# A change to a kernel

A Trainium2 kernel in raw Bass. Each change is traced through the code before it is run; then its result is given, and at the end why.

## The inputs

From the reference program:

~~~python
kernel_name = 'mk_vit_tower_d1_tok_img768_r4_6ebbcb'
~~~

The reference program's inputs, by name, type and shape:

~~~text
x: float32 [32, 3, 96, 96]
L0_tok_W: float32 [192, 768]
L0_tok_b: float32 [192]
L0_attn_w_norm1: float32 [192]
L0_attn_W_in: float32 [384, 192]
L0_attn_W_gate: float32 [384, 192]
L0_attn_W_xproj: float32 [128, 384]
L0_attn_W_dt: float32 [384, 96]
L0_attn_b_dt: float32 [384]
L0_attn_A_log: float32 [384, 16]
L0_attn_D_skip: float32 [384]
L0_attn_W_out: float32 [192, 384]
L0_attn_w_ffn_norm: float32 [192]
L0_attn_W_up: float32 [512, 192]
L0_attn_W_gate_ffn: float32 [512, 192]
L0_attn_W_down: float32 [192, 512]
L0_ffn_scale: float32 [192]
L0_ffn_gate_w: float32 [16, 192]
L0_ffn_gate_b: float32 [16]
L0_ffn_w1: float32 [16, 192, 384]
L0_ffn_b1: float32 [16, 384]
L0_ffn_w2: float32 [16, 192, 192]
L0_ffn_b2: float32 [16, 192]
~~~

## The kernel

This version passes the check below. Parts that the changes do not touch are left out, as marked.

~~~python
from contextlib import ExitStack
import numpy as np
import concourse.bass as bass
import concourse.mybir as mybir
F32 = mybir.dt.float32
F32R = mybir.dt.float32r
ALU = mybir.AluOpType
ACT = mybir.ActivationFunctionType
AX = mybir.AxisListType
P = 128
IMAGES, TOKENS_PER_IMAGE = 32, 36
CHUNK_IMAGES = 8
CHUNKS = IMAGES // CHUNK_IMAGES
T = CHUNK_IMAGES * TOKENS_PER_IMAGE
PATCH_DIM, HIDDEN, INNER, STATES, DT_RANK, FFN_DIM = 768, 192, 384, 16, 96, 512
REST = HIDDEN - P
EXPERTS, TOP_K, EXPERT_DIM = 16, 4, 192
KP = PATCH_DIM // P
NJ = INNER // P
NF = FFN_DIM // P
D8 = P // STATES
GROUPS_PER_BLOCK = P // D8
PAIRS = EXPERTS // 2
UNITS = 3 * PAIRS
PAIR_COLS = 6 * P
STEPS_PER_BLOCK = STATES // 2
SCAN_STEPS = NJ * STEPS_PER_BLOCK
HALVES = 2 * SCAN_STEPS
A_SLOTS, STATE_SLOTS, READ_SLOTS = 4, 3, 3
RT = T // 3
LIMIT, ALPHA = 7.0, 1.702
HID_TILES = 12
PAD_LOGIT = -3.0e38
MIX_ROWS = 32 + EXPERTS
DOWNS = 3 * (UNITS // 2)
LOG1P = ((-2.3294668197631836, 0.4346165060997009), (1.0091787576675415, 1.1116931438446045),
         (-1.430558443069458, 2.7158021926879883), (-0.08503787219524384, 3.2738332748413086))
LOG1P_SCALE = 0.005126102039759846
FACTORS = len(LOG1P)
POLY_STEPS = FACTORS + 1
ROOT_STEPS = 2
class Signal:
    def __init__(self, semaphore, per_chunk, unit=1):
        self.sem, self.per_chunk, self.unit = semaphore, per_chunk, unit
    def at(self, chunk, k):
        return (chunk * self.per_chunk + k) * self.unit
def after_first(chunk):
    return not isinstance(chunk, int)
def schedule():
# ... lines 50 to 77 left out
    out, half, scaled, downs, after_scan = [], 0, -1, 0, False
# ... lines 79 to 85 left out
        for _ in range(min(len(pieces), len(pieces) if last else PIECES_BEFORE.get(s, 0))):
# ... lines 87 to 94 left out
        for _ in range(DOWNS if last else DOWNS_BEFORE.get(s, 0)):
# ... lines 96 to 106 left out
PIECES_BEFORE = {("embed", 0): 1, ("center", 0): 1, ("variance", 0): 4, ("scale", 0): 2, ("inproj", 0): 2,
# ... lines 108 to 112 left out
DOWNS_BEFORE = {("collect", i): 1 for i in range(1, 22)}
SPLIT_BEFORE = [("inproj", 1), ("inproj", 2), ("xproj", 0), *(("decay", 2 * n + 2) for n in range(10)),
                ("variance2", 0), ("ffn", 0), ("ffn", 1)]
def vit_tower(nc, patches, embed_w, in_w, in_w_rest, xproj_w, dt_w, out_w, ffn_w, ffn_w_rest,
# ... lines 117 to 119 left out
    ORDER = schedule()
    with ExitStack() as ctx:
        def sb(name, shape, dt=F32):
            return ctx.enter_context(nc.sbuf_tensor(name, shape, dt))
        def signal(name, per_chunk, unit=1):
            return Signal(ctx.enter_context(nc.semaphore(name)), per_chunk, unit)
# ... lines 126 to 135 left out
        w_router_rest = sb("w_router_rest", [P, EXPERTS])
        b_router = sb("b_router", [RT, EXPERTS])
        w2 = sb("w2", [P, UNITS, HIDDEN])
        b2 = sb("b2", [P, 2 * P])
        vec = sb("vec", [P, vectors.shape[1]])
        decay = sb("decay", [P, NJ, STATES])
        decay_rows = sb("decay_rows", [NJ * GROUPS_PER_BLOCK, P])
        pick_unit = sb("pick_unit", [P, UNITS, P], F32R)
        pick_state = sb("pick_state", [P, 2, P], F32R)
        mean_ones = sb("mean_ones", [P, P])
        mean_rest = sb("mean_rest", [P, P])
        ident = sb("ident", [P, P])
        ones = sb("ones", [RT, P])
        after_wait = sb("after_wait", [RT, 1])
        at, first = {}, 0
# ... lines 151 to 154 left out
        def col(name, k):
            return vec[:, at[name] + k:at[name] + k + 1]
# ... lines 157 to 180 left out
        read = sb("read", [P, READ_SLOTS, 2 * T])
# ... lines 182 to 188 left out
        top8 = sb("top8", [RT, 3, 8])
        top4 = sb("top4", [RT, 3, 8])
        route = sb("route", [RT, 3, EXPERTS])
        chosen = sb("chosen", [RT, 3, EXPERTS])
        route_sum = sb("route_sum", [RT, 2, 3])
        mix_w = sb("mix_w", [P, T])
        mix_parts = sb("mix_parts", [P, T], F32R)
        HALF = PAIR_COLS // 2
        w1 = sb("w1", [P, 2, 3, PAIR_COLS], F32R)
        scratch = sb("scratch", [P, 9 * T])
        w1_raw = scratch[:, 0:3 * 2 * HALF].rearrange("p (b a n) -> p b a n", b=3, a=2)
        def piece(n):
            return scratch[:, n * T:(n + 1) * T]
        l_raw, g_tanh, g_act, glu = (piece(0), piece(1)), piece(2), piece(3), piece(4)
        g_min, l_clip = (piece(5), piece(6)), (piece(7), piece(8))
        hid = sb("hid", [P, HID_TILES, T])
        result = sb("result", [P, 2, T])
        pa = ctx.enter_context(nc.psum_tensor("pa", [P, 3, 512], F32))
        pb = ctx.enter_context(nc.psum_tensor("pb", [P, 5, 512], F32))
        GATE, LINEAR, WEIGHT, SUM, SUM_REST = range(5)
        w1_store = nc.dram_tensor("w1_store", [PAIRS, P, 3, PAIR_COLS], F32).ap()
        first_tiles = [signal(f"first_tiles{n}", 0) for n in range(KP // 2)]
        load_embed = signal("load_embed", 0)
        load_ssm = signal("load_ssm", 0)
        decay_turned = signal("decay_turned", 0)
        load_decay = signal("load_decay", 0)
        load_late = signal("load_late", 0)
        constants = signal("constants", 0)
        rows_zeroed = signal("rows_zeroed", 0)
        in_halved = signal("in_halved", 0)
        bias_raised = signal("bias_raised", 0)
        picks_rounded = signal("picks_rounded", 0)
# ... lines 221 to 273 left out
        t_low_ready = signal("t_low_ready", 1)
        pe_logits = signal("pe_logits", 1)
        route_steps = signal("route_steps", 10)
        route_exp = signal("route_exp", 1)
        pe_mix = signal("pe_mix", 1)
        mix_copied = signal("mix_copied", 1)
        mix_high = signal("mix_high", 1)
        mix_low = signal("mix_low", 1)
        w1_in = [signal(f"w1_in{k}", PAIRS // 2, 16) for k in range(2)]
        pe_gate = signal("pe_gate", UNITS)
        pe_linear = signal("pe_linear", UNITS)
        pe_weight = signal("pe_weight", UNITS)
        linear_copied = signal("linear_copied", UNITS)
        gate_min = signal("gate_min", UNITS)
        linear_clip = signal("linear_clip", UNITS)
        g_tanh_ready = signal("g_tanh_ready", UNITS)
        gate_act = signal("gate_act", UNITS)
        glu_ready = signal("glu_ready", UNITS)
        hid_ready = signal("hid_ready", UNITS)
        pe_hid = signal("pe_hid", UNITS // 2)
# ... lines 294 to 296 left out
        def run(engine, steps):
            for phase, step, i in ORDER:
                if phase == "A" and step in steps:
                    steps[step](0, i)
                elif phase == "prologue" and step in steps:
                    steps[step](i)
            with engine.Fori(1, CHUNKS) as c:
                for phase, step, i in ORDER:
                    name = step if phase == "A" else "experts_" + step
                    if phase != "prologue" and name in steps:
                        steps[name](c if phase == "A" else c - 1, i)
            for phase, step, i in ORDER:
                if phase == "B" and "experts_" + step in steps:
                    steps["experts_" + step](CHUNKS - 1, i)
        raw_decay = result[:, 1, 0:NJ * GROUPS_PER_BLOCK]
        raw_state = result[0:64, 0, 0:2 * P].rearrange("p (k n) -> p k n", k=2)
        raw_unit = hid[0:MIX_ROWS, :, :].rearrange("p a t -> p (a t)")[:, 0:UNITS * P]\
            .rearrange("p (n m) -> p n m", n=UNITS)
        def scan_half(g):
            j, n = divmod(g, STATES)
            return j, n, pa[:, g % 2, 0:T], a_bar[:, g % A_SLOTS, :]
        def state_half(g):
            return state[:, g // 2 % STATE_SLOTS, g % 2 * T:(g % 2 + 1) * T]
        def over_images(ap):
            return ap.rearrange("p (n l) -> p n l", n=CHUNK_IMAGES)[:, :, 1:TOKENS_PER_IMAGE]
        def c_pair(i):
            n = 2 * i % STATES
            return c_all[:, n:n + 2, :].rearrange("p k t -> p (k t)")
        def twice(ap):
            return ap.unsqueeze(1).to_broadcast([P, 2, T])
        EMBED_LOADS = ((vec[:, :], vectors), (mean_ones[:, :], ones_mean),
                       (ident[:, :], identity), (raw_decay, decay_log))
        SSM_LOADS = ((w_in[:, :, :], in_w), (w_in_rest[0:REST, :, :], in_w_rest),
                     (w_xproj[:, :, :], xproj_w), (raw_state, state_pick),
                     (w_dt[:, :], dt_w))
        LATE_LOADS = ((w_out[:, :, :], out_w), (w_ffn[:, :, :], ffn_w), (w_ffn_rest[0:REST, :, :], ffn_w_rest),
                      (w_down[:, :, :], ffn_down), (w_router[:, :], router_w),
                      (w_router_rest[0:REST, :], router_w_rest),
                      (b_router[:, :], router_b.to_broadcast([RT, EXPERTS])),
                      (w2[:, :, :], expert_w2), (b2[0:EXPERTS, 0:HIDDEN], expert_b2),
                      (raw_unit, unit_pick))
        @block.sync
        def _(sp):
            def load_raw(n):
                e, half = divmod(n, 2)
                sp.dma_start(w1_raw[:, n % 3, :, :], expert_w1[e][:, :, half * HALF:(half + 1) * HALF])\
                    .then_inc(w1_raw_in[n % 3].sem, 16)
            def split_w1(n):
                if n >= 3:
                    sp.wait_ge(w1_low_done.sem, 2 * (n - 2))
                if n >= 4 and n % 2 == 0:
                    e = n // 2 - 2
                    sp.dma_start(w1_store[e], w1[:, e % 2, :, :].bitcast(F32)).then_inc(w1_stored[e % 2].sem, 16)
                if n >= 3:
                    load_raw(n)
                if n == 2 * PAIRS - 1:
                    for e in (PAIRS - 2, PAIRS - 1):
                        sp.wait_ge(w1_low_done.sem, 2 * (2 * e + 2))
                        sp.dma_start(w1_store[e], w1[:, e % 2, :, :].bitcast(F32))\
                            .then_inc(w1_stored[e % 2].sem, 16)
                    for k in range(2):
                        sp.wait_ge(w1_stored[k].sem, 16 * PAIRS // 2)
                    for k in range(2):
                        sp.dma_start(w1[:, k, :, :].bitcast(F32), w1_store[k]).then_inc(w1_in[k].sem, 16)
            def center(c, _):
                sp.wait_ge(pe_embed.sem, pe_embed.at(c, 2))
                sp.dma_start(x_patch[:, :, :], patches[c]).then_inc(patches_in.sem, 16)
            def experts_linear(c, un):
                e = un // 3
                in_loop = after_first(c)
                if un % 3 == 2 and (e + 2 < PAIRS or in_loop):
                    sp.wait_ge(pe_linear.sem, pe_linear.at(c, un + 1))
                    sp.dma_start(w1[:, e % 2, :, :].bitcast(F32), w1_store[(e + 2) % PAIRS])\
                        .then_inc(w1_in[e % 2].sem, 16)
            def experts_finish(c, _):
                sp.wait_ge(result_part.sem, result_part.at(c, 1))
                sp.dma_start(out_main[c], result[:, 0, :]).then_inc(stored.sem, 16)
                sp.wait_ge(result_part.sem, result_part.at(c, 3))
                sp.dma_start(out_rest[c], result[0:REST, 1, :]).then_inc(stored.sem, 16)
            for n in range(KP // 2):
                k = slice(2 * n, 2 * n + 2)
                sp.dma_start(w_embed[:, k, :], embed_w[:, k, :]).then_inc(first_tiles[n].sem, 16)
                sp.dma_start(x_patch[:, k, :], patches[CHUNKS - 1][:, k, :]).then_inc(first_tiles[n].sem, 16)
            for dst, src in EMBED_LOADS:
                sp.dma_start(dst, src).then_inc(load_embed.sem, 16)
            for dst, src in SSM_LOADS:
                sp.dma_start(dst, src).then_inc(load_ssm.sem, 16)
            for n in range(3):
                load_raw(n)
            sp.wait_ge(decay_exp.sem, 1)
            for j in range(NJ):
                sp.dma_start(decay[:, j, :], decay_rows[P // D8 * j:P // D8 * (j + 1), :]
                             .rearrange("a (b n) -> a b n", n=STATES)).then_inc(load_decay.sem, 16)
            sp.wait_ge(constants.sem, 1)
            for dst, src in LATE_LOADS:
                sp.dma_start(dst, src).then_inc(load_late.sem, 16)
            run(sp, {"split_w1": split_w1, "center": center,
                     "experts_linear": experts_linear, "experts_finish": experts_finish})
            sp.wait_ge(patches_in.sem, 16 * CHUNKS)
            sp.wait_ge(stored.sem, 2 * 16 * CHUNKS)
        @block.tensor
        def _(pe):
            def mm(out, lhsT, rhs, start, stop):
                return nc.tensor.matmul(out, lhsT, rhs, start=start, stop=stop)
            def embed(c, _):
# ... lines 402 to 412 left out
            def feature_mean(bank, x, done):
                mm(pa[:, bank, 0:T], mean_ones[:, :], x[:, 0, :], True, False)
                mm(pa[:, bank, 0:T], mean_rest[:, :], x[:, 1, :], False, True).then_inc(done.sem, 1)
# ... lines 416 to 424 left out
            def token_means(bank):
                for i in range(3):
                    o = pa[0:RT, bank, i:i + 1]
                    mm(o, squares[:, 0, RT * i:RT * (i + 1)], mean_ones[:, 0:1], True, False)
                    last = mm(o, squares[:, 1, RT * i:RT * (i + 1)], mean_rest[:, 0:1], False, True)
                last.then_inc(pe_var.sem, 1)
            def spread_roots(c, n, banks):
                pe.wait_ge(root_steps.sem, root_steps.at(c, ROOT_STEPS * n))
                for k, bank in enumerate(banks):
                    last = mm(pa[:, bank, 0:T], ones[0:RT, :],
                              diag[:, 3 * k:3 * k + 3, :].rearrange("p i t -> p (i t)"), True, True)
                last.then_inc(pe_root.sem, 1)
            def variance(c, _):
                pe.wait_ge(squared.sem, squared.at(c, 1))
                token_means(2)
            def scale(c, _):
                if not after_first(c):
                    pe.wait_ge(decay_exp.sem, 1)
                spread_roots(c, 1, (0, 1))
# ... lines 444 to 471 left out
            def spread(bank, which, n):
                pick = pick_state[:, which, n:n + 1].to_broadcast([P, P])
                return mm(pa[:, bank, 0:T], pick, bc_parts[:, :], True, True)
# ... lines 475 to 503 left out
            def outproj(c, _):
                if not after_first(c):
                    pe.wait_ge(load_late.sem, 16 * len(LATE_LOADS))
                pe.wait_ge(y_ready.sem, y_ready.at(c, NJ))
                for m in range(2):
                    for j in range(NJ):
                        last = mm(pa[:, m, 0:T], w_out[:, j, m * P:(m + 1) * P], y[:, j, :], j == 0, j == NJ - 1)
                last.then_inc(pe_out.sem, 1)
            def variance2(c, _):
                pe.wait_ge(squared.sem, squared.at(c, 2))
                token_means(2)
            def scale2(c, _):
                spread_roots(c, 2, (0,))
# ... lines 517 to 535 left out
            def center3(c, _):
                pe.wait_ge(h1_ready.sem, h1_ready.at(c, 1))
                feature_mean(0, h0, pe_mean)
            def variance3(c, _):
                pe.wait_ge(squared.sem, squared.at(c, 3))
                token_means(1)
            def scale3(c, _):
                if not after_first(c):
                    pe.wait_ge(picks_rounded.sem, 2)
                    pe.wait_ge(bias_raised.sem, 1)
                spread_roots(c, 3, (0, 2))
            def experts_topk(c, _):
                pe.wait_ge(t_ready.sem, t_ready.at(c, 2))
                for i in range(3):
                    o = pb[0:RT, GATE, EXPERTS * i:EXPERTS * (i + 1)]
                    mm(o, t_in[:, 0, RT * i:RT * (i + 1)], w_router[:, :], True, False)
                    last = mm(o, t_in[:, 1, RT * i:RT * (i + 1)], w_router_rest[:, :], False, True)
                last.then_inc(pe_logits.sem, 1)
            def experts_weights(c, _):
                pe.wait_ge(route_steps.sem, route_steps.at(c, 10))
                for i in range(3):
                    last = nc.tensor.transpose(pb[0:EXPERTS, LINEAR, RT * i:RT * (i + 1)], route[:, i, :],
                                               ident[0:RT, 0:RT])
                last.then_inc(pe_mix.sem, 1)
            def experts_start(c, _):
                if not after_first(c):
                    pe.wait_ge(constants.sem, 1)
                pe.wait_ge(mix_copied.sem, mix_copied.at(c, 1))
                pe.wait_ge(mix_high.sem, mix_high.at(c, 1))
                pe.wait_ge(mix_low.sem, mix_low.at(c, 1))
                pe.wait_ge(t_high_ready.sem, t_high_ready.at(c, 1))
                pe.wait_ge(t_low_ready.sem, t_low_ready.at(c, 1))
                mm(pb[:, SUM, 0:T], b2[:, 0:P], mix_w[:, :], True, False)
                mm(pb[:, SUM_REST, 0:T], b2[:, P:2 * P], mix_w[:, :], True, False)
            def experts_up(bank, e, first):
                cols = slice(first, first + P)
                o = pb[:, bank, 0:T]
                w = w1[:, e % 2, :, cols]
                mm(o, w[:, 0, :], t_high[:, 0, :], True, False)
                mm(o, w[:, 1, :], t_high[:, 0, :], False, False)
                mm(o, w[:, 0, :], t_low[:, 0, :], False, False)
                mm(o, w[:, 2, :], t_high[:, 1, :], False, False)
                return mm(o, w[:, 2, :], t_low[:, 1, :], False, True)
            def experts_gate(c, un):
                e, k = divmod(un, 3)
                if k == 0:
                    pe.wait_ge(w1_in[e % 2].sem, w1_in[e % 2].at(c, e // 2 + 1))
                if un:
                    pe.wait_ge(gate_min.sem, gate_min.at(c, un))
                experts_up(GATE, e, 2 * k * P).then_inc(pe_gate.sem, 1)
            def experts_linear(c, un):
                e, k = divmod(un, 3)
                if un:
                    pe.wait_ge(linear_copied.sem, linear_copied.at(c, un))
                experts_up(LINEAR, e, (2 * k + 1) * P).then_inc(pe_linear.sem, 1)
            def experts_scale(c, un):
                if un:
                    pe.wait_ge(hid_ready.sem, hid_ready.at(c, un))
                mm(pb[:, WEIGHT, 0:T], pick_unit[:, un, :], mix_parts[:, :], True, True).then_inc(pe_weight.sem, 1)
            def experts_down(c, n):
                pair, part = divmod(n, 3)
                first = 2 * pair
                if part == 0:
                    pe.wait_ge(hid_ready.sem, hid_ready.at(c, first + 2))
                if part < 2:
                    un = first + part
                    mm(pb[:, SUM, 0:T], w2[:, un, 0:P], hid[:, un % HID_TILES, :], False, un == UNITS - 1)
                else:
                    for k in range(2):
                        last = mm(pb[k * REST:(k + 1) * REST, SUM_REST, 0:T], w2[:, first + k, P:HIDDEN],
                                  hid[:, (first + k) % HID_TILES, :], False, pair == UNITS // 2 - 1)
                    last.then_inc(pe_hid.sem, 1)
            run(pe, {
                "embed": embed, "center": center, "variance": variance, "scale": scale, "inproj": inproj,
                "xproj": xproj, "delta": delta, "broadcast": broadcast, "fill": fill, "collect": collect, "outproj": outproj, "variance2": variance2, "scale2": scale2,
                "ffn": ffn_up, "down": down, "center3": center3, "variance3": variance3, "scale3": scale3,
                "experts_topk": experts_topk, "experts_weights": experts_weights,
                "experts_start": experts_start, "experts_gate": experts_gate,
                "experts_linear": experts_linear, "experts_scale": experts_scale,
                "experts_down": experts_down})
        @block.scalar
        def _(act):
            def activate(out, in_, func, **kw):
                return nc.scalar.activation(out, in_, func, **kw)
            def embed(c, _):
                if after_first(c):
# ... lines 622 to 626 left out
            def center(c, _):
                act.wait_ge(is_centered.sem, is_centered.at(c, 1))
                activate(squares[:, :, :], centered[:, :, :], ACT.Square).then_inc(squared.sem, 1)
                if not after_first(c):
                    act.wait_ge(decay_turned.sem, 1)
                    activate(decay_rows[:, :], pa[0:NJ * GROUPS_PER_BLOCK, 0, 0:P], ACT.Exp).then_inc(decay_exp.sem, 1)
            def inproj(c, j):
                act.wait_ge(pe_in.sem, pe_in.at(c, 2 * j + 2))
# ... lines 635 to 665 left out
            def log1p(c, j):
                if j == 0:
                    act.wait_ge(v_abs.sem, v_abs.at(c, NJ))
                    activate(sp_exp[:, 1:NJ, :], sp_exp[:, 1:NJ, :], ACT.Exp, scale=-1.0).then_inc(exp_ready.sem, 1)
            def decay_step(c, i):
                if not after_first(c) and i == 0:
                    act.wait_ge(constants.sem, 1)
# ... lines 673 to 675 left out
                for g in (2 * i, 2 * i + 1):
                    j, n, _, a = scan_half(g)
                    if g >= A_SLOTS:
                        act.wait_ge(scanned.sem, scanned.at(c, g - A_SLOTS + 1))
                    activate(over_images(a), over_images(dt[:, j, :]), ACT.Exp, scale=decay[:, j, n:n + 1])\
                        .then_inc(decayed.sem, 1)
            def outproj(c, _):
                if not after_first(c):
                    act.wait_ge(load_late.sem, 16 * len(LATE_LOADS))
                    act.wait_ge(rows_zeroed.sem, 1)
                    activate(pick_unit[0:MIX_ROWS, :, :], raw_unit, ACT.Copy).then_inc(picks_rounded.sem, 1)
            def split_w1(n):
                e, half = divmod(n, 2)
                cols = slice(half * HALF, (half + 1) * HALF)
                act.wait_ge(w1_raw_in[n % 3].sem, 16 * (n // 3 + 1))
                if e >= 2:
                    act.wait_ge(w1_stored[e % 2].sem, 16 * (e // 2))
                activate(w1[:, e % 2, 0, cols], w1_raw[:, n % 3, 0, :], ACT.Copy)
                activate(w1[:, e % 2, 2, cols], w1_raw[:, n % 3, 1, :], ACT.Copy).then_inc(w1_high_done.sem, 1)
            def variance2(c, _):
                act.wait_ge(y1_ready.sem, y1_ready.at(c, 2))
                activate(squares[:, :, :], y1[:, :, :], ACT.Square).then_inc(squared.sem, 1)
            def ffn_gate_tanh(c, k):
                act.wait_ge(pe_ffn.sem, pe_ffn.at(c, 2 * k + 1))
# ... lines 700 to 703 left out
            def center3(c, _):
                act.wait_ge(is_centered.sem, is_centered.at(c, 2))
                activate(squares[:, :, :], centered[:, :, :], ACT.Square).then_inc(squared.sem, 1)
            def scale3(c, _):
                if after_first(c):
                    act.wait_ge(pe_linear.sem, pe_linear.at(c - 1, UNITS))
                act.wait_ge(t_ready.sem, t_ready.at(c, 2))
                activate(t_high[:, :, :], t_in[:, :, :], ACT.Copy).then_inc(t_high_ready.sem, 1)
                if after_first(c):
                    act.wait_ge(stored.sem, stored.at(c - 1, 2))
            def experts_topk(c, _):
                act.wait_ge(route_steps.sem, route_steps.at(c, 6))
                activate(route[:, :, :], route[:, :, :], ACT.Exp).then_inc(route_exp.sem, 1)
            def experts_weights(c, _):
                act.wait_ge(pe_mix.sem, pe_mix.at(c, 1))
                activate(mix_w[0:EXPERTS, :], pb[0:EXPERTS, LINEAR, 0:T], ACT.Copy).then_inc(mix_copied.sem, 1)
                act.wait_ge(mix_copied.sem, mix_copied.at(c, 1))
                activate(mix_parts[0:EXPERTS, :], mix_w[0:EXPERTS, :], ACT.Copy).then_inc(mix_high.sem, 1)
            def experts_linear(c, un):
                act.wait_ge(pe_linear.sem, pe_linear.at(c, un + 1))
                if un >= 2:
                    act.wait_ge(linear_clip.sem, linear_clip.at(c, un - 1))
                activate(l_raw[un % 2], pb[:, LINEAR, 0:T], ACT.Identity, bias=col("b1_linear", un))\
                    .then_inc(linear_copied.sem, 1)
            def experts_mix(c, un):
                act.wait_ge(gate_min.sem, gate_min.at(c, un + 1))
                if un:
                    act.wait_ge(gate_act.sem, gate_act.at(c, un))
                activate(g_tanh, g_min[un % 2], ACT.Tanh, scale=ALPHA / 2).then_inc(g_tanh_ready.sem, 1)
            act.wait_ge(load_embed.sem, 16 * len(EMBED_LOADS))
            run(act, {
                "embed": embed, "center": center, "inproj": inproj, "xproj": xproj, "delta": delta,
                "broadcast": broadcast, "square": square, "log1p": log1p,
                "split_w1": split_w1, "decay": decay_step, "outproj": outproj,
                "variance2": variance2, "ffn": ffn_gate_tanh, "center3": center3, "scale3": scale3,
                "experts_topk": experts_topk,
                "experts_weights": experts_weights, "experts_linear": experts_linear,
                "experts_mix": experts_mix})
        @block.vector
        def _(dve):
# ... lines 744 to 759 left out
            def variance(c, _):
                roots(c, 1, 2, 1e-5, 1e-6)
# ... lines 762 to 827 left out
            def outproj(c, _):
                dve.wait_ge(pe_out.sem, pe_out.at(c, 1))
                dve.tensor_tensor(y1[:, :, :], y1[:, :, :], pa[:, 0:2, 0:T], ALU.add).then_inc(y1_ready.sem, 1)
            def variance2(c, _):
                roots(c, 2, 2, 1e-6, 0.0)
# ... lines 833 to 858 left out
            def variance3(c, _):
                roots(c, 3, 1, 1e-5, 1e-5)
            def scale3(c, _):
                dve.wait_ge(pe_root.sem, pe_root.at(c, 3))
                for m in range(2):
                    dve.scalar_tensor_tensor(t_in[:, m, :], centered[:, m, :], col("norm3", m),
                                             pa[:, 2, 0:T], ALU.mult, ALU.mult).then_inc(t_ready.sem, 1)
                dve.tensor_tensor(base[:, :, :], centered[:, :, :], twice(pa[:, 0, 0:T]), ALU.mult)\
                    .then_inc(base_ready.sem, 1)
                dve.wait_ge(t_high_ready.sem, t_high_ready.at(c, 1))
                dve.wait_ge(t_ready.sem, t_ready.at(c, 2))
                dve.tensor_tensor(t_low[:, :, :], t_in[:, :, :], t_high[:, :, :].bitcast(F32), ALU.subtract)\
                    .then_inc(t_low_ready.sem, 1)
            def experts_topk(c, _):
                E = EXPERTS
                dve.wait_ge(pe_logits.sem, pe_logits.at(c, 1))
                if not after_first(c):
                    dve.wait_ge(load_late.sem, 16 * len(LATE_LOADS))
                dve.tensor_tensor(logits[:, :, 0:E], pb[0:RT, GATE, 0:3 * E].rearrange("p (i e) -> p i e", i=3),
                                  b_router[:, :].unsqueeze(1).to_broadcast([RT, 3, E]), ALU.add)\
                    .then_inc(route_steps.sem, 1)
                dve.wait_ge(route_steps.sem, route_steps.at(c, 1))
                dve.memset(after_wait[:, :], 0.0)
                for i in range(3):
                    last = dve.max(top8[:, i, :], logits[:, i, 0:E])
                last.then_inc(route_steps.sem, 1)
                dve.wait_ge(route_steps.sem, route_steps.at(c, 2))
                dve.tensor_copy(top4[:, :, 0:TOP_K], top8[:, :, 0:TOP_K]).then_inc(route_steps.sem, 1)
                dve.wait_ge(route_steps.sem, route_steps.at(c, 3))
                dve.memset(after_wait[:, :], 0.0)
                for i in range(3):
                    last = dve.match_replace(replaced[:, i, :], top4[:, i, :], logits[:, i, :], -PAD_LOGIT)
                last.then_inc(route_steps.sem, 1)
                dve.wait_ge(route_steps.sem, route_steps.at(c, 4))
                dve.tensor_tensor(chosen[:, :, :], replaced[:, :, 0:E], logits[:, :, 0:E], ALU.not_equal)\
                    .then_inc(route_steps.sem, 1)
                dve.tensor_tensor(route[:, :, :], logits[:, :, 0:E],
                                  top8[:, :, 0:1].to_broadcast([RT, 3, E]), ALU.subtract)\
                    .then_inc(route_steps.sem, 1)
                dve.wait_ge(route_steps.sem, route_steps.at(c, 5))
                dve.wait_ge(route_exp.sem, route_exp.at(c, 1))
                dve.tensor_tensor(route[:, :, :], route[:, :, :], chosen[:, :, :], ALU.mult)\
                    .then_inc(route_steps.sem, 1)
                dve.wait_ge(route_steps.sem, route_steps.at(c, 7))
                dve.reduce_sum(route_sum[:, 0, :], route[:, :, :], AX.X).then_inc(route_steps.sem, 1)
                dve.wait_ge(route_steps.sem, route_steps.at(c, 8))
                dve.reciprocal(route_sum[:, 1, :], route_sum[:, 0, :]).then_inc(route_steps.sem, 1)
                dve.wait_ge(route_steps.sem, route_steps.at(c, 9))
                dve.tensor_tensor(route[:, :, :], route[:, :, :],
                                  route_sum[:, 1, :].unsqueeze(2).to_broadcast([RT, 3, E]), ALU.mult)\
                    .then_inc(route_steps.sem, 1)
            def experts_weights(c, _):
                dve.wait_ge(mix_high.sem, mix_high.at(c, 1))
                dve.tensor_tensor(mix_parts[32:32 + EXPERTS, :], mix_w[0:EXPERTS, :], mix_parts[0:EXPERTS, :].bitcast(F32),
                                  ALU.subtract).then_inc(mix_low.sem, 1)
            def experts_gate(c, un):
                dve.wait_ge(pe_gate.sem, pe_gate.at(c, un + 1))
                if un >= 2:
                    dve.wait_ge(gate_act.sem, gate_act.at(c, un - 1))
                dve.tensor_scalar(g_min[un % 2], pb[:, GATE, 0:T], col("b1_gate", un), LIMIT, ALU.add, ALU.min)\
                    .then_inc(gate_min.sem, 1)
            def experts_linear(c, un):
                dve.wait_ge(linear_copied.sem, linear_copied.at(c, un + 1))
                if un >= 2:
                    dve.wait_ge(glu_ready.sem, glu_ready.at(c, un - 1))
                dve.tensor_scalar(l_clip[un % 2], l_raw[un % 2], 1.0 + LIMIT, 1.0 - LIMIT, ALU.min, ALU.max)\
                    .then_inc(linear_clip.sem, 1)
            def experts_mix(c, un):
                dve.wait_ge(g_tanh_ready.sem, g_tanh_ready.at(c, un + 1))
                if un:
                    dve.wait_ge(glu_ready.sem, glu_ready.at(c, un))
                dve.scalar_tensor_tensor(g_act, g_tanh, 1.0, g_min[un % 2], ALU.add, ALU.mult)\
                    .then_inc(gate_act.sem, 1)
            def experts_scale(c, un):
                dve.wait_ge(glu_ready.sem, glu_ready.at(c, un + 1))
                dve.wait_ge(pe_weight.sem, pe_weight.at(c, un + 1))
                if un >= HID_TILES:
                    dve.wait_ge(pe_hid.sem, pe_hid.at(c, (un - HID_TILES) // 2 + 1))
                dve.tensor_tensor(hid[:, un % HID_TILES, :], glu, pb[:, WEIGHT, 0:T], ALU.mult)\
                    .then_inc(hid_ready.sem, 1)
            def experts_finish(c, _):
                dve.wait_ge(base_ready.sem, base_ready.at(c, 2))
                dve.wait_ge(pe_hid.sem, pe_hid.at(c, UNITS // 2))
                dve.tensor_tensor(result[:, 0, :], base[:, 0, :], pb[:, SUM, 0:T], ALU.add)\
                    .then_inc(result_part.sem, 1)
                dve.tensor_tensor(result[0:REST, 1, :], base[0:REST, 1, :], pb[0:REST, SUM_REST, 0:T], ALU.add)\
                    .then_inc(result_part.sem, 1)
                dve.wait_ge(result_part.sem, result_part.at(c, 2))
                dve.tensor_tensor(result[0:REST, 1, :], result[0:REST, 1, :], pb[REST:P, SUM_REST, 0:T], ALU.add)\
                    .then_inc(result_part.sem, 1)
            dve.memset(mean_rest[0:REST, :], 1 / HIDDEN)
            dve.memset(mean_rest[REST:P, :], 0.0)
            dve.memset(w_in_rest[REST:P, :, :], 0.0)
            dve.memset(pick_state[64:P, :, :].bitcast(F32), 0.0)
            dve.memset(w_ffn_rest[REST:P, :, :], 0.0)
            dve.memset(w_router_rest[REST:P, :], 0.0)
            dve.memset(pick_unit[32:64, :, :].bitcast(F32), 0.0)
            dve.memset(pick_unit[64:P, :, :].bitcast(F32), 0.0).then_inc(rows_zeroed.sem, 1)
            dve.wait_ge(load_embed.sem, 16 * len(EMBED_LOADS))
            dve.wait_ge(constants.sem, 1)
            run(dve, {
                "center": center, "variance": variance, "scale": scale, "inproj": inproj, "xproj": xproj,
                "delta": delta, "log1p": log1p, "fill": fill, "advance": advance,
                "read": read_states, "collect": collect, "outproj": outproj, "variance2": variance2,
                "scale2": scale2, "ffn": ffn_product, "down": down, "center3": center3,
                "variance3": variance3, "scale3": scale3, "experts_topk": experts_topk,
                "experts_weights": experts_weights, "experts_gate": experts_gate,
                "experts_linear": experts_linear, "experts_mix": experts_mix,
                "experts_scale": experts_scale, "experts_finish": experts_finish})
        @block.gpsimd
        def _(pool):
            def take_roots(c, n):
                pool.wait_ge(root_steps.sem, root_steps.at(c, ROOT_STEPS * (n - 1) + 1))
                pool.tensor_tensor(root[:, 1, :], root[:, 0, :], minus_half[:, :], ALU.pow)\
                    .then_inc(root_taken.sem, 1)
            def scale(c, _):
                if not after_first(c):
                    pool.wait_ge(load_decay.sem, 16 * NJ)
                    pool.tensor_scalar(decay[:, :, :], decay[:, :, :], -1.0, None, ALU.mult)\
                        .then_inc(decay_ready.sem, 1)
                    pool.tensor_scalar(pick_state[0:64, :, :], raw_state, 1.0, None, ALU.mult)\
                        .then_inc(picks_rounded.sem, 1)
            def split_w1(n):
                e, half = divmod(n, 2)
                cols = slice(half * HALF, (half + 1) * HALF)
                pool.wait_ge(w1_high_done.sem, n + 1)
                pool.tensor_tensor(w1[:, e % 2, 1, cols], w1_raw[:, n % 3, 0, :],
                                   w1[:, e % 2, 0, cols].bitcast(F32), ALU.subtract).then_inc(w1_low_done.sem, 1)
                pool.wait_ge(w1_low_done.sem, 2 * n + 1)
                low = w1[REST:P, e % 2, 2, cols]
                pool.tensor_tensor(low, w1_raw[REST:P, n % 3, 1, :], low.bitcast(F32), ALU.subtract)\
                    .then_inc(w1_low_done.sem, 1)
                pool.wait_ge(w1_low_done.sem, 2 * n + 2)
            def drive_u(c, j):
                pool.wait_ge(poly.sem, poly.at(c, POLY_STEPS * (j + 1)))
                pool.tensor_tensor(u[:, j, :], dt[:, j, :], z[:, j, :], ALU.mult).then_inc(u_ready.sem, 1)
            def outproj(c, _):
                if not after_first(c):
                    pool.wait_ge(load_late.sem, 16 * len(LATE_LOADS))
                    linear = vec[:, at["b1_linear"]:at["b1_linear"] + UNITS]
                    pool.tensor_scalar(linear, linear, 1.0, None, ALU.add).then_inc(bias_raised.sem, 1)
            def read_states(c, i):
# ... lines 1001 to 1007 left out
                pool.tensor_tensor(read[:, i % READ_SLOTS, :], state[:, i % STATE_SLOTS, :], c_pair(i), ALU.mult)\
                    .then_inc(read_out.sem, 1)
            def scale3(c, _):
                pool.wait_ge(base_ready.sem, base_ready.at(c, 1))
                pool.tensor_tensor(base[:, :, :], base[:, :, :], h0[:, :, :], ALU.add).then_inc(base_ready.sem, 1)
            def experts_mix(c, un):
                pool.wait_ge(gate_act.sem, gate_act.at(c, un + 1))
                pool.wait_ge(linear_clip.sem, linear_clip.at(c, un + 1))
                if un:
                    pool.wait_ge(hid_ready.sem, hid_ready.at(c, un))
                pool.tensor_tensor(glu, g_act, l_clip[un % 2], ALU.mult).then_inc(glu_ready.sem, 1)
            pool.memset(ones[:, :], 1.0)
            pool.memset(minus_half[:, :], -0.5)
            for k, (shift, _) in enumerate(LOG1P):
                pool.memset(shifts[:, k:k + 1], shift)
            pool.memset(a_bar[:, :, :], 0.0)
            pool.memset(bc_parts[:, :].bitcast(F32), 0.0)
            pool.memset(mix_parts[:, :].bitcast(F32), 0.0)
            pool.memset(mix_w[:, :], 0.0)
            pool.memset(b2[:, :], 0.0)
            pool.memset(logits[:, :, EXPERTS:EXPERTS + 4], PAD_LOGIT)
            pool.memset(top4[:, :, TOP_K:8], PAD_LOGIT).then_inc(constants.sem, 1)
            pool.wait_ge(constants.sem, 1)
            pool.wait_ge(load_ssm.sem, 16 * len(SSM_LOADS))
            pool.tensor_scalar(w_in[:, 0, :], w_in[:, 0, :], 0.5, None, ALU.mult)
            pool.tensor_scalar(w_in_rest[0:REST, 0, :], w_in_rest[0:REST, 0, :], 0.5, None, ALU.mult)\
                .then_inc(in_halved.sem, 1)
            run(pool, {
                "scale": scale, "variance": lambda c, _: take_roots(c, 1),
                "variance2": lambda c, _: take_roots(c, 2), "variance3": lambda c, _: take_roots(c, 3),
                "split_w1": split_w1, "drive_u": drive_u, "read": read_states, "outproj": outproj, "scale3": scale3, "experts_mix": experts_mix})
def _twice(w):
    return np.concatenate([w, w[..., P:HIDDEN]], axis=-1)
def _tiles(w, n):
    return w.reshape(n, P, -1).transpose(1, 0, 2)
def _picks():
    unit = np.zeros((MIX_ROWS, UNITS, P), np.float32)
# ... lines 1045 to 1049 left out
        for un in range(UNITS):
# ... lines 1051 to 1060 left out
def _layout(i):
# ... lines 1062 to 1076 left out
    w1, b1, w2 = i["L0_ffn_w1"], i["L0_ffn_b1"][:, None], i["L0_ffn_w2"]
    I = EXPERT_DIM
# ... lines 1079 to 1085 left out
    w2 = w2.reshape(PAIRS, 2, I, HIDDEN)
    w2 = np.concatenate([w2[:, :, :P], w2[:, :, P:].reshape(PAIRS, 1, P, HIDDEN)], axis=1)
# ... lines 1088 to 1097 left out
def kernel(**inputs):
# ... lines 1099 to 1102 left out
    for name, a in _layout({k: np.asarray(v) for k, v in inputs.items()}).items():
        a = np.ascontiguousarray(a)
        arrays[name] = a
        args[name] = nc.dram_tensor(name, a.shape, mybir.dt.from_np(a.dtype), kind="ExternalInput").ap()
    args["out_main"] = nc.dram_tensor("out_main", (CHUNKS, P, T), F32, kind="ExternalOutput").ap()
    args["out_rest"] = nc.dram_tensor("out_rest", (CHUNKS, REST, T), F32, kind="ExternalOutput").ap()
# ... lines 1109 to 1113 left out
~~~

## The check

Each version is built for the chip and then run in the instruction-level simulator with its race detector on. The run must end, and the outputs must be finite and agree with the reference within bounds. A version can fail by a data race, a semaphore race, a deadlock, NaN or inf, wrong values, a read of memory that it has not written, or a refusal by the build. The simulator fills memory that was never written with NaN and refuses most reads of bytes that still belong to an earlier tile.

## Change 1, to the kernel above

~~~diff
--- before.py
+++ after.py
@@ -30,6 +30,7 @@
 RT = T // 3
 LIMIT, ALPHA = 7.0, 1.702
 HID_TILES = 12
+ROUTE_SLOTS = 4
 PAD_LOGIT = -3.0e38
 MIX_ROWS = 32 + EXPERTS
 DOWNS = 3 * (UNITS // 2)
@@ -140,7 +141,6 @@
         vec = sb("vec", [P, vectors.shape[1]])
         decay = sb("decay", [P, NJ, STATES])
         decay_rows = sb("decay_rows", [NJ * GROUPS_PER_BLOCK, P])
-        pick_unit = sb("pick_unit", [P, UNITS, P], F32R)
         pick_state = sb("pick_state", [P, 2, P], F32R)
         mean_ones = sb("mean_ones", [P, P])
         mean_rest = sb("mean_rest", [P, P])
@@ -192,7 +192,8 @@
         chosen = sb("chosen", [RT, 3, EXPERTS])
         route_sum = sb("route_sum", [RT, 2, 3])
         mix_w = sb("mix_w", [P, T])
-        mix_parts = sb("mix_parts", [P, T], F32R)
+        mix_half = sb("mix_half", [EXPERTS, T])
+        route_rows = sb("route_rows", [P, ROUTE_SLOTS, T])
         HALF = PAIR_COLS // 2
         w1 = sb("w1", [P, 2, 3, PAIR_COLS], F32R)
         scratch = sb("scratch", [P, 9 * T])
@@ -204,8 +205,9 @@
         hid = sb("hid", [P, HID_TILES, T])
         result = sb("result", [P, 2, T])
         pa = ctx.enter_context(nc.psum_tensor("pa", [P, 3, 512], F32))
-        pb = ctx.enter_context(nc.psum_tensor("pb", [P, 5, 512], F32))
-        GATE, LINEAR, WEIGHT, SUM, SUM_REST = range(5)
+        pb = ctx.enter_context(nc.psum_tensor("pb", [P, 4, 512], F32))
+        GATE, LINEAR, SUM, SUM_REST = range(4)
+        mix_rows = nc.dram_tensor("mix_rows", [EXPERTS, T], F32).ap()
         w1_store = nc.dram_tensor("w1_store", [PAIRS, P, 3, PAIR_COLS], F32).ap()
         first_tiles = [signal(f"first_tiles{n}", 0) for n in range(KP // 2)]
         load_embed = signal("load_embed", 0)
@@ -277,12 +279,12 @@
         route_exp = signal("route_exp", 1)
         pe_mix = signal("pe_mix", 1)
         mix_copied = signal("mix_copied", 1)
-        mix_high = signal("mix_high", 1)
-        mix_low = signal("mix_low", 1)
+        mix_halved = signal("mix_halved", 1)
+        mix_kept = signal("mix_kept", 1, 16)
+        route_in = [signal(f"route_in{k}", UNITS // ROUTE_SLOTS, 32) for k in range(ROUTE_SLOTS)]
         w1_in = [signal(f"w1_in{k}", PAIRS // 2, 16) for k in range(2)]
         pe_gate = signal("pe_gate", UNITS)
         pe_linear = signal("pe_linear", UNITS)
-        pe_weight = signal("pe_weight", UNITS)
         linear_copied = signal("linear_copied", UNITS)
         gate_min = signal("gate_min", UNITS)
         linear_clip = signal("linear_clip", UNITS)
@@ -310,8 +312,6 @@
                     steps["experts_" + step](CHUNKS - 1, i)
         raw_decay = result[:, 1, 0:NJ * GROUPS_PER_BLOCK]
         raw_state = result[0:64, 0, 0:2 * P].rearrange("p (k n) -> p k n", k=2)
-        raw_unit = hid[0:MIX_ROWS, :, :].rearrange("p a t -> p (a t)")[:, 0:UNITS * P]\
-            .rearrange("p (n m) -> p n m", n=UNITS)
         def scan_half(g):
             j, n = divmod(g, STATES)
             return j, n, pa[:, g % 2, 0:T], a_bar[:, g % A_SLOTS, :]
@@ -333,8 +333,7 @@
                       (w_down[:, :, :], ffn_down), (w_router[:, :], router_w),
                       (w_router_rest[0:REST, :], router_w_rest),
                       (b_router[:, :], router_b.to_broadcast([RT, EXPERTS])),
-                      (w2[:, :, :], expert_w2), (b2[0:EXPERTS, 0:HIDDEN], expert_b2),
-                      (raw_unit, unit_pick))
+                      (w2[:, :, :], expert_w2), (b2[0:EXPERTS, 0:HIDDEN], expert_b2))
         @block.sync
         def _(sp):
             def load_raw(n):
@@ -368,6 +367,23 @@
                     sp.wait_ge(pe_linear.sem, pe_linear.at(c, un + 1))
                     sp.dma_start(w1[:, e % 2, :, :].bitcast(F32), w1_store[(e + 2) % PAIRS])\
                         .then_inc(w1_in[e % 2].sem, 16)
+            def load_route(un):
+                pair, k = divmod(un, 3)
+                slot = un % ROUTE_SLOTS
+                for half in range(2):
+                    e = 2 * pair + (k if k < 2 else half)
+                    sp.dma_start(route_rows[half * REST:(half + 1) * REST, slot, :],
+                                 mix_rows[e:e + 1, :].to_broadcast([REST, T])).then_inc(route_in[slot].sem, 16)
+            def experts_start(c, _):
+                sp.wait_ge(mix_halved.sem, mix_halved.at(c, 1))
+                sp.dma_start(mix_rows, mix_half[:, :]).then_inc(mix_kept.sem, 16)
+                sp.wait_ge(mix_kept.sem, mix_kept.at(c, 1))
+                for un in range(ROUTE_SLOTS):
+                    load_route(un)
+            def experts_scale(c, un):
+                if un + ROUTE_SLOTS < UNITS:
+                    sp.wait_ge(hid_ready.sem, hid_ready.at(c, un + 1))
+                    load_route(un + ROUTE_SLOTS)
             def experts_finish(c, _):
                 sp.wait_ge(result_part.sem, result_part.at(c, 1))
                 sp.dma_start(out_main[c], result[:, 0, :]).then_inc(stored.sem, 16)
@@ -391,6 +407,7 @@
             for dst, src in LATE_LOADS:
                 sp.dma_start(dst, src).then_inc(load_late.sem, 16)
             run(sp, {"split_w1": split_w1, "center": center,
+                     "experts_start": experts_start, "experts_scale": experts_scale,
                      "experts_linear": experts_linear, "experts_finish": experts_finish})
             sp.wait_ge(patches_in.sem, 16 * CHUNKS)
             sp.wait_ge(stored.sem, 2 * 16 * CHUNKS)
@@ -541,7 +558,6 @@
                 token_means(1)
             def scale3(c, _):
                 if not after_first(c):
-                    pe.wait_ge(picks_rounded.sem, 2)
                     pe.wait_ge(bias_raised.sem, 1)
                 spread_roots(c, 3, (0, 2))
             def experts_topk(c, _):
@@ -561,8 +577,6 @@
                 if not after_first(c):
                     pe.wait_ge(constants.sem, 1)
                 pe.wait_ge(mix_copied.sem, mix_copied.at(c, 1))
-                pe.wait_ge(mix_high.sem, mix_high.at(c, 1))
-                pe.wait_ge(mix_low.sem, mix_low.at(c, 1))
                 pe.wait_ge(t_high_ready.sem, t_high_ready.at(c, 1))
                 pe.wait_ge(t_low_ready.sem, t_low_ready.at(c, 1))
                 mm(pb[:, SUM, 0:T], b2[:, 0:P], mix_w[:, :], True, False)
@@ -588,10 +602,6 @@
                 if un:
                     pe.wait_ge(linear_copied.sem, linear_copied.at(c, un))
                 experts_up(LINEAR, e, (2 * k + 1) * P).then_inc(pe_linear.sem, 1)
-            def experts_scale(c, un):
-                if un:
-                    pe.wait_ge(hid_ready.sem, hid_ready.at(c, un))
-                mm(pb[:, WEIGHT, 0:T], pick_unit[:, un, :], mix_parts[:, :], True, True).then_inc(pe_weight.sem, 1)
             def experts_down(c, n):
                 pair, part = divmod(n, 3)
                 first = 2 * pair
@@ -611,8 +621,7 @@
                 "ffn": ffn_up, "down": down, "center3": center3, "variance3": variance3, "scale3": scale3,
                 "experts_topk": experts_topk, "experts_weights": experts_weights,
                 "experts_start": experts_start, "experts_gate": experts_gate,
-                "experts_linear": experts_linear, "experts_scale": experts_scale,
-                "experts_down": experts_down})
+                "experts_linear": experts_linear, "experts_down": experts_down})
         @block.scalar
         def _(act):
             def activate(out, in_, func, **kw):
@@ -679,11 +688,6 @@
                         act.wait_ge(scanned.sem, scanned.at(c, g - A_SLOTS + 1))
                     activate(over_images(a), over_images(dt[:, j, :]), ACT.Exp, scale=decay[:, j, n:n + 1])\
                         .then_inc(decayed.sem, 1)
-            def outproj(c, _):
-                if not after_first(c):
-                    act.wait_ge(load_late.sem, 16 * len(LATE_LOADS))
-                    act.wait_ge(rows_zeroed.sem, 1)
-                    activate(pick_unit[0:MIX_ROWS, :, :], raw_unit, ACT.Copy).then_inc(picks_rounded.sem, 1)
             def split_w1(n):
                 e, half = divmod(n, 2)
                 cols = slice(half * HALF, (half + 1) * HALF)
@@ -717,8 +721,10 @@
             def experts_weights(c, _):
                 act.wait_ge(pe_mix.sem, pe_mix.at(c, 1))
                 activate(mix_w[0:EXPERTS, :], pb[0:EXPERTS, LINEAR, 0:T], ACT.Copy).then_inc(mix_copied.sem, 1)
-                act.wait_ge(mix_copied.sem, mix_copied.at(c, 1))
-                activate(mix_parts[0:EXPERTS, :], mix_w[0:EXPERTS, :], ACT.Copy).then_inc(mix_high.sem, 1)
+                if after_first(c):
+                    for k in range(ROUTE_SLOTS):
+                        act.wait_ge(route_in[k].sem, route_in[k].at(c, 0))
+                activate(mix_half[:, :], pb[0:EXPERTS, LINEAR, 0:T], ACT.Copy, scale=0.5).then_inc(mix_halved.sem, 1)
             def experts_linear(c, un):
                 act.wait_ge(pe_linear.sem, pe_linear.at(c, un + 1))
                 if un >= 2:
@@ -734,7 +740,7 @@
             run(act, {
                 "embed": embed, "center": center, "inproj": inproj, "xproj": xproj, "delta": delta,
                 "broadcast": broadcast, "square": square, "log1p": log1p,
-                "split_w1": split_w1, "decay": decay_step, "outproj": outproj,
+                "split_w1": split_w1, "decay": decay_step,
                 "variance2": variance2, "ffn": ffn_gate_tanh, "center3": center3, "scale3": scale3,
                 "experts_topk": experts_topk,
                 "experts_weights": experts_weights, "experts_linear": experts_linear,
@@ -907,10 +913,6 @@
                 dve.tensor_tensor(route[:, :, :], route[:, :, :],
                                   route_sum[:, 1, :].unsqueeze(2).to_broadcast([RT, 3, E]), ALU.mult)\
                     .then_inc(route_steps.sem, 1)
-            def experts_weights(c, _):
-                dve.wait_ge(mix_high.sem, mix_high.at(c, 1))
-                dve.tensor_tensor(mix_parts[32:32 + EXPERTS, :], mix_w[0:EXPERTS, :], mix_parts[0:EXPERTS, :].bitcast(F32),
-                                  ALU.subtract).then_inc(mix_low.sem, 1)
             def experts_gate(c, un):
                 dve.wait_ge(pe_gate.sem, pe_gate.at(c, un + 1))
                 if un >= 2:
@@ -929,13 +931,6 @@
                     dve.wait_ge(glu_ready.sem, glu_ready.at(c, un))
                 dve.scalar_tensor_tensor(g_act, g_tanh, 1.0, g_min[un % 2], ALU.add, ALU.mult)\
                     .then_inc(gate_act.sem, 1)
-            def experts_scale(c, un):
-                dve.wait_ge(glu_ready.sem, glu_ready.at(c, un + 1))
-                dve.wait_ge(pe_weight.sem, pe_weight.at(c, un + 1))
-                if un >= HID_TILES:
-                    dve.wait_ge(pe_hid.sem, pe_hid.at(c, (un - HID_TILES) // 2 + 1))
-                dve.tensor_tensor(hid[:, un % HID_TILES, :], glu, pb[:, WEIGHT, 0:T], ALU.mult)\
-                    .then_inc(hid_ready.sem, 1)
             def experts_finish(c, _):
                 dve.wait_ge(base_ready.sem, base_ready.at(c, 2))
                 dve.wait_ge(pe_hid.sem, pe_hid.at(c, UNITS // 2))
@@ -951,9 +946,7 @@
             dve.memset(w_in_rest[REST:P, :, :], 0.0)
             dve.memset(pick_state[64:P, :, :].bitcast(F32), 0.0)
             dve.memset(w_ffn_rest[REST:P, :, :], 0.0)
-            dve.memset(w_router_rest[REST:P, :], 0.0)
-            dve.memset(pick_unit[32:64, :, :].bitcast(F32), 0.0)
-            dve.memset(pick_unit[64:P, :, :].bitcast(F32), 0.0).then_inc(rows_zeroed.sem, 1)
+            dve.memset(w_router_rest[REST:P, :], 0.0).then_inc(rows_zeroed.sem, 1)
             dve.wait_ge(load_embed.sem, 16 * len(EMBED_LOADS))
             dve.wait_ge(constants.sem, 1)
             run(dve, {
@@ -962,9 +955,8 @@
                 "read": read_states, "collect": collect, "outproj": outproj, "variance2": variance2,
                 "scale2": scale2, "ffn": ffn_product, "down": down, "center3": center3,
                 "variance3": variance3, "scale3": scale3, "experts_topk": experts_topk,
-                "experts_weights": experts_weights, "experts_gate": experts_gate,
-                "experts_linear": experts_linear, "experts_mix": experts_mix,
-                "experts_scale": experts_scale, "experts_finish": experts_finish})
+                "experts_gate": experts_gate,
+                "experts_linear": experts_linear, "experts_mix": experts_mix, "experts_finish": experts_finish})
         @block.gpsimd
         def _(pool):
             def take_roots(c, n):
@@ -1016,13 +1008,20 @@
                 if un:
                     pool.wait_ge(hid_ready.sem, hid_ready.at(c, un))
                 pool.tensor_tensor(glu, g_act, l_clip[un % 2], ALU.mult).then_inc(glu_ready.sem, 1)
+            def experts_scale(c, un):
+                pool.wait_ge(glu_ready.sem, glu_ready.at(c, un + 1))
+                slot = un % ROUTE_SLOTS
+                pool.wait_ge(route_in[slot].sem, route_in[slot].at(c, un // ROUTE_SLOTS + 1))
+                if un >= HID_TILES:
+                    pool.wait_ge(pe_hid.sem, pe_hid.at(c, (un - HID_TILES) // 2 + 1))
+                pool.tensor_tensor(hid[:, un % HID_TILES, :], glu, route_rows[:, slot, :], ALU.mult)\
+                    .then_inc(hid_ready.sem, 1)
             pool.memset(ones[:, :], 1.0)
             pool.memset(minus_half[:, :], -0.5)
             for k, (shift, _) in enumerate(LOG1P):
                 pool.memset(shifts[:, k:k + 1], shift)
             pool.memset(a_bar[:, :, :], 0.0)
             pool.memset(bc_parts[:, :].bitcast(F32), 0.0)
-            pool.memset(mix_parts[:, :].bitcast(F32), 0.0)
             pool.memset(mix_w[:, :], 0.0)
             pool.memset(b2[:, :], 0.0)
             pool.memset(logits[:, :, EXPERTS:EXPERTS + 4], PAD_LOGIT)
@@ -1035,7 +1034,8 @@
             run(pool, {
                 "scale": scale, "variance": lambda c, _: take_roots(c, 1),
                 "variance2": lambda c, _: take_roots(c, 2), "variance3": lambda c, _: take_roots(c, 3),
-                "split_w1": split_w1, "drive_u": drive_u, "read": read_states, "outproj": outproj, "scale3": scale3, "experts_mix": experts_mix})
+                "split_w1": split_w1, "drive_u": drive_u, "read": read_states, "outproj": outproj, "scale3": scale3, "experts_mix": experts_mix,
+                "experts_scale": experts_scale})
 def _twice(w):
     return np.concatenate([w, w[..., P:HIDDEN]], axis=-1)
 def _tiles(w, n):
~~~

### Trace

1. The hunks in order.
 - `ROUTE_SLOTS = 4` is new.
 - `pick_unit`, `mix_parts` and `raw_unit` go. `mix_half` [16, 288] and `route_rows` [128, 4, 288] come.
 - `pb` drops from 5 banks to 4 and the WEIGHT bank goes. DRAM `mix_rows` [16, 288] comes.
 - `mix_high`, `mix_low` and `pe_weight` go. `mix_halved`, `mix_kept` (unit 16) and `route_in[0..3]` (6 per chunk, unit 32) come.
 - The `unit_pick` load goes.
 - SP gains `load_route`, `experts_start` and `experts_scale`.
 - PE loses the `picks_rounded`, `mix_high` and `mix_low` waits and the WEIGHT matmul.
 - ACT loses `outproj`, and its second activation in `experts_weights` changes source and target.
 - DVE loses `experts_weights`, `experts_scale` and two memsets; `rows_zeroed` moves to the router memset.
 - Pool gains `experts_scale`, which multiplies `glu` by `route_rows`, and loses one memset.

2. Space and banks. `pick_unit` gave up 24*128*4 = 12288 bytes per partition, `mix_parts` and `mix_half` are the same width, and `route_rows` costs 4*288*4 = 4608. SBUF shrinks. PSUM is 3 + 4 = 7 of 8 banks, with GATE, LINEAR, SUM and SUM_REST as 0..3. Closed by the sums.

3. Operand legality. The Pool multiply reads `glu`, which is a scratch piece, and `route_rows`, and writes `hid`; all are SBUF, so the Trainium skill's PSUM page, which bars GpSimd from PSUM, is respected. `mix_half` is written by ACT from PSUM partitions 0..15 to SBUF partitions 0..15, in fp32. The DMAs are DRAM to SBUF, with a source broadcast like `router_b.to_broadcast`.

4. Which expert feeds which rows? For `un` = 0, `pair` = 0 and k = 0, so both 64-row halves take row 0. For `un` = 13, pair = 4, k = 1, both halves take row 9. For `un` = 23, pair = 7, k = 2, the halves take rows 14 and 15. This matches `w2`, where the third unit of a pair joins the two 64-row remainders. The factor 0.5 has to match what `_picks` put in the matrix; that line is left out.

5. `route_in` counts. Slot 0 serves units 0, 4, ..., 20, two DMAs of 16 each. Chunk 0 waits at 32, 64, ..., 192; chunk 1 starts at 224. Can a wait be met by the next load's partial increments? The load of unit `un + 4` follows `sp.wait_ge(hid_ready.sem, hid_ready.at(c, un + 1))`, and Pool raises that only after its own `route_in` wait. One pair is in flight per slot, so the full 32 is required each time. The same wait covers the overwrite of a slot after its read.

6. Across chunks: is `mix_half` or `mix_rows` overwritten early? In the loop the experts receive `c - 1`, and `after_first` is true. The waits are at 192 times the chunk, 0 for chunk 0. In the tail the argument is the integer 3, so `after_first(3)` is false and the four waits vanish. Does another chain cover it? PE's last `experts_down` of chunk 2 waits for `hid_ready` of all 24 units, Pool raised those after `route_in`, and SP issued those loads after `mix_kept`. DVE's `experts_finish` waits for `pe_hid`, and its later `experts_topk` leads to `route_steps`, then `pe_mix`, on which ACT waits. The chain closes without the four waits, and the same chain orders slots 0..3 of the next `experts_start`.

7. `hid` now has Pool as its writer. For un < 12 there is no `pe_hid` wait in the new block. The multiply follows `glu_ready`, which follows `gate_act` from DVE's `experts_mix`; DVE passed `experts_finish` of the previous chunk with `pe_hid.at(c, 12)` before that. For un = 12 the wait is 1 and for un = 23 it is 6, which release tiles 0 and 11. Closed.

8. Pool's neighbours. `experts_mix(un)` waits for `hid_ready.at(c, un)`, now raised by Pool itself. That holds if `scale` of un - 1 precedes `mix` of un in ORDER; the other order would stop Pool for ever. `schedule` and `units` are left out, so this stays open and carries little weight.

9. The ACT change in `experts_weights`. Before, the second activation read `mix_w`, in SBUF. Now it is `activate(mix_half[:, :], pb[0:EXPERTS, LINEAR, 0:T], ACT.Copy, scale=0.5).then_inc(mix_halved.sem, 1)`: a second read of the LINEAR bank, on partitions 0..15, after the one that raises `mix_copied`.

10. Who writes LINEAR next? PE does, in `experts_linear(c, 0)`, through `experts_up(LINEAR, ...)` on `pb[:, 1, 0:288]`, quadrant 0 included. Its only wait sits under `if un:`, so unit 0 has none. The earlier PE waits in `experts_start` are `mix_copied`, `t_high_ready` and `t_low_ready`; the `mix_high` wait was removed and no `mix_halved` wait replaced it. `experts_gate(c, 0)` adds only `w1_in`.

11. Does some other chain bring `mix_halved` to PE? Its only printed waiter is SP in `experts_start`. SP then issues route loads that reach Pool, and Pool's result reaches PE only at `hid_ready`, which PE waits for in `experts_down`, after LINEAR unit 0. `w1_in` for pairs 0 and 1 of a chunk comes from SP's `experts_linear` for units 20 and 23 of the previous chunk, issued before this `mix_halved`. `t_high_ready` comes from `scale3`, ahead of this activation in ACT's queue. DVE's `t_low_ready` is as early.

12. In the loop, steps of phase A may sit between these on PE and wait on later ACT work; those lines are left out. In the tail only phase B runs for chunk 3, so the printed waits are all there are. `mix_copied` says the first activation is done, not the second. The ACT read and the PE write of bank LINEAR, quadrant 0, have no order. The Trainium skill's PSUM page says that two engines on one bank and quadrant must be kept apart by a semaphore, and that colliding reads return wrong data.

13. Removed blocks otherwise. `picks_rounded` is still raised by Pool for `pick_state`; its printed waiter of 2 is gone. `rows_zeroed` still gets its one increment.

14. Weighing: the counts, slots and cross-chunk reuse close. The unseen Pool order is only a possibility. The unordered second read of LINEAR follows from printed lines, whatever the actual timing, so a race report between ACT's `mix_half` copy and PE's first linear matmul is expected.

Verdict before the run: it fails with a data race (chance of passing: 8 in 100).

### Result

The version failed with a data race.

~~~text
PsumBankConflict: PSUM bank conflict (core 0): PE WRITE(pb) and the earlier Activation READ(pb) both use PSUM bank 4, partitions 0-31, and nothing orders them: the earlier instruction is Activation instruction #134 and engine PE is only synchronized with Activation instructions through #133.
Prior Instruction I-2361 : ACT Activation wait:S[route_in3]>=R[Activation_tmp_2355] out=[dt.float32@mix_half_set:[[288, 16], [1, 288]]] in=[dt.float32@pb_set+512:[[2048, 16], [1, 288]], 0, 0.5, 0] func=ActivationFunctionType.Copy  update:S[mix_halved]++1
Current Instruction I-783 :  PE Matmult out=[dt.float32@pb_set+512:[[2048, 128], [1, 288]]] in=[dt.float32r@t_high_set:[[576, 128], [1, 288]], dt.float32r@w1_set+128:[[4608, 128], [1, 128]]] start_tensor_calc=True stop_tensor_calc=False tile_size=(128, 128) tile_position=(0, 0) 
~~~

## Trying a fix

Steps 9 to 12 found this fault. Activation instruction #134 is the `mix_half` copy that raises `mix_halved`; #133, through which PE is synchronized, is the `mix_w` copy. PE's matmul at `pb_set+512` is unit 0 into LINEAR, bank 4. PE needs a `mix_halved` wait, put where `mix_high` stood.

~~~diff
--- before.py
+++ after.py
@@ -578,4 +578,5 @@
                     pe.wait_ge(constants.sem, 1)
                 pe.wait_ge(mix_copied.sem, mix_copied.at(c, 1))
+                pe.wait_ge(mix_halved.sem, mix_halved.at(c, 1))
                 pe.wait_ge(t_high_ready.sem, t_high_ready.at(c, 1))
                 pe.wait_ge(t_low_ready.sem, t_low_ready.at(c, 1))
~~~

The wait puts both ACT reads of LINEAR before unit 0's matmul. It closes no cycle: the `mix_half` copy needs only `pe_mix` and the previous chunk's `route_in` counts, and PE has raised `pe_mix` by then. The remaining risk was hidden behind the first report: if the left-out ORDER puts `experts_mix` of a unit before `experts_scale` of the one before, Pool waits for its own `hid_ready` and the run deadlocks. A pass is more likely than not. Chance of passing: 77 in 100.

The patched version passed the check.

The run confirms the cure: with the `mix_halved` wait, both ACT reads of LINEAR come before unit 0's matmul. The deadlock feared over the left-out Pool order did not appear; the patched version was not run on a chip. The wait also holds the two SUM matmuls and `experts_gate(c, 0)`, which do not touch LINEAR. Placed in `experts_linear` for unit 0, it would leave them free; no run tested that.

## Why change 1 failed

The deciding rule is in the code (no wait for the last read reaches the bank's next writer) and in the Trainium skill's PSUM page: two engines on one bank and quadrant must be kept apart by a semaphore. Before the change the second activation read `mix_w` in SBUF, and PE also waited for `mix_high`.

On a chip, an overlap raises `PSUM_COLLISION` with wrong data by that page, and a late read would take PE's numbers. Whether the timing overlaps was not run.

The trace in hindsight. The forecast before the first run was right. Steps 9 to 11 decided it.

Step 3 is false at "The DMAs are DRAM to SBUF": `sp.dma_start(mix_rows, mix_half[:, :])` goes from SBUF to DRAM. Step 11 is false for chunk 0 at "of the previous chunk": there `split_w1` issues `w1_in` for pairs 0 and 1, also before `mix_halved`. Its "only at `hid_ready`" is too strong as well: Pool's order also reaches PE through `glu_ready`, DVE's `linear_clip` and ACT's `linear_copied`, but only for units after 0. Step 10 leaves out the `constants` wait that `experts_start` has in the tail, which does not order this read, and in step 6 the wait for all 24 units stands in call 33 of `experts_down`, where `part == 0`, not in the last call, 35; neither changes the verdict.

Step 12 left the loop open and argued from the tail; I-2361 waits on `route_in3`, a wait only the loop form has, so the conflict shows in the loop. Steps 4 and 8 rested on left-out lines; the patched version keeps the 0.5 and the Pool order and passes, which settles both for the simulator.

To carry over. When a change adds a read of a PSUM bank or drops a wait that followed one, check that the next write by another engine to that bank and quadrant is ordered, by its own wait or through a chain, after every earlier read, not only the first.
